# Division step of the WKV mix for the last group: VectorE reciprocal in place of the ScalarE logarithm and exponential

A Trainium2 kernel in raw Bass, reviewed for correctness before it was run.

## The reference

~~~python
import numpy as np
import jax
import jax.numpy as jnp
def _softmax(x, axis=-1):
    return jax.nn.softmax(x, axis=axis)
def _gelu(x):
    return jax.nn.gelu(x, approximate=True)
def _silu(x):
    return jax.nn.silu(x)
def _sigmoid(x):
    return jax.nn.sigmoid(x)
def _layernorm(x, axis=-1, eps=1e-05):
    m = jnp.mean(x, axis=axis, keepdims=True)
    v = jnp.var(x, axis=axis, keepdims=True)
    return (x - m) / jnp.sqrt(v + eps)
def _scatter_add(tgt, idx, src, axis=0):
    return tgt.at[idx].add(src)
def _segment_sum(src, seg, n):
    return jax.ops.segment_sum(src, seg, n)
kernel_name = 'mk_flamingo_gated_d1_seqx_r8_3654a6'
def setup_inputs(seed: int=0):
    np.random.seed(seed)
    _w = jnp.asarray
    def _rec_inputs():
        import jax
        import jax.numpy as jnp
        _rk = jax.random.key(seed)
        x = 0.0001212 + 1 * jax.random.normal(jax.random.fold_in(_rk, 1), (8, 128, 256), jnp.float32)
        _lenS = 128 - jax.random.randint(jax.random.fold_in(_rk, 7), (8,), 0, max(1, 128 // 4) + 1, jnp.int32)
        _lenS2 = 128 - jax.random.randint(jax.random.fold_in(_rk, 8), (8,), 0, max(1, 128 // 4) + 1, jnp.int32)
        _ctx_2048P = jax.random.normal(jax.random.fold_in(_rk, 11), (8, 16, 256), jnp.float32)
        _ctx_2048c = jax.random.dirichlet(jax.random.fold_in(_rk, 511), 0.3 * jnp.ones((16,), jnp.float32), (8, 128))
        _ctx_2048t = jnp.einsum('bsk,bkd->bsd', _ctx_2048c, _ctx_2048P)
        _ctx_2048t = _ctx_2048t * jax.lax.rsqrt(jnp.mean(jnp.square(_ctx_2048t)) + 1e-12) * 0.953939
        ctx_2048 = 0.000173663 + 1.0001 * (_ctx_2048t + 0.3 * jax.random.normal(jax.random.fold_in(_rk, 611), (8, 128, 256), jnp.float32))
        _g = jax.random.normal(jax.random.fold_in(_rk, 9001), (2, 1), jnp.float32)
        _g = jnp.sign(_g) * jnp.maximum(jnp.abs(_g), 1.0) + (_g == 0) * 1.0
        g_xattn = _g[0]
        g_ffn = _g[1]
        return (x, ctx_2048, g_xattn, g_ffn)
    x, ctx_2048, g_xattn, g_ffn = _rec_inputs()
    def _L0_xattn_setup():
        import jax, jax.numpy as jnp
        import numpy as np
        B_DIM, T_DIM, C_DIM = (16, 128, 256)
        def _wkv(w, u, k, v):
            Bn, Tn, Cn = k.shape
            NEG_INF = jnp.float32(-1e+38)
            def step(carry, kv_t):
                p, q, o = carry
                kt, vt = kv_t
                no = jnp.maximum(o, u + kt)
                A = jnp.exp(o - no)
                E = jnp.exp(u + kt - no)
                y = (A * p + E * vt) / (A * q + E)
                no2 = jnp.maximum(w + o, kt)
                A2 = jnp.exp(w + o - no2)
                E2 = jnp.exp(kt - no2)
                return ((A2 * p + E2 * vt, A2 * q + E2, no2), y)
            init = (jnp.zeros((Bn, Cn), k.dtype), jnp.zeros((Bn, Cn), k.dtype), jnp.full((Bn, Cn), NEG_INF, k.dtype))
            kT = jnp.moveaxis(k, 1, 0)
            vT = jnp.moveaxis(v, 1, 0)
            _, yT = jax.lax.scan(step, init, (kT, vT))
            return jnp.moveaxis(yT, 0, 1)
        key = jax.random.key(seed)
        k1, k2, k3, k4 = jax.random.split(key, 4)
        w = -jnp.exp(jax.random.normal(k1, (C_DIM,), jnp.float32))
        u = jax.random.normal(k2, (C_DIM,), jnp.float32)
        k = jax.random.normal(k3, (B_DIM, T_DIM, C_DIM), jnp.float32)
        v = jax.random.normal(k4, (B_DIM, T_DIM, C_DIM), jnp.float32)
        return {'B': B_DIM, 'T': T_DIM, 'C': C_DIM, 'w': w, 'u': u, 'k': k, 'v': v}
    _L0_xattn_all = _L0_xattn_setup()
    _L0_xattn_in = {k: v for k, v in _L0_xattn_all.items() if k in ('w', 'u')}
    del _L0_xattn_all
    def _L0_ffn_setup():
        import jax, jax.numpy as jnp
        import numpy as np
        HIDDEN = 256
        INTER = 1024
        SCALE = 64.0
        def fwht(x):
            orig_shape = x.shape
            n = orig_shape[-1]
            x = x.reshape(-1, n)
            h = 1
            while h < n:
                x = x.reshape(-1, n // (2 * h), 2, h)
                a, b = (x[:, :, 0, :], x[:, :, 1, :])
                x = jnp.stack([a + b, a - b], axis=2).reshape(-1, n)
                h *= 2
            return (x / jnp.sqrt(jnp.asarray(n, x.dtype))).reshape(orig_shape)
        key = jax.random.key(seed)
        ks = jax.random.split(key, 8)
        inp = jax.random.normal(ks[0], (4, 256, HIDDEN), dtype=jnp.float32)
        SU_ug = jnp.where(jax.random.bernoulli(ks[1], 0.5, (HIDDEN,)), 1.0, -1.0).astype(jnp.float32)
        SU_dp = jnp.where(jax.random.bernoulli(ks[2], 0.5, (INTER,)), 1.0, -1.0).astype(jnp.float32)
        Wscale_ug = jax.random.uniform(ks[3], (2 * INTER,), jnp.float32, 0.5, 1.5)
        Wscale_dp = jax.random.uniform(ks[4], (HIDDEN,), jnp.float32, 0.5, 1.5)
        W_up = jax.random.normal(ks[5], (INTER, HIDDEN), dtype=jnp.float32) * 0.02
        W_gate = jax.random.normal(ks[6], (INTER, HIDDEN), dtype=jnp.float32) * 0.02
        W_down = jax.random.normal(ks[7], (HIDDEN, INTER), dtype=jnp.float32) * 0.02
        return {'input': inp, 'SU_ug': SU_ug, 'SU_dp': SU_dp, 'Wscale_ug': Wscale_ug, 'Wscale_dp': Wscale_dp, 'W_up': W_up, 'W_gate': W_gate, 'W_down': W_down}
    _L0_ffn_all = _L0_ffn_setup()
    _L0_ffn_in = {k: v for k, v in _L0_ffn_all.items() if k in ('SU_ug', 'SU_dp', 'Wscale_ug', 'Wscale_dp', 'W_up', 'W_gate', 'W_down')}
    del _L0_ffn_all
    return {'x': x, 'ctx_2048': ctx_2048, 'g_xattn': g_xattn, 'g_ffn': g_ffn, 'L0_xattn_w': _L0_xattn_in['w'], 'L0_xattn_u': _L0_xattn_in['u'], 'L0_ffn_SU_ug': _L0_ffn_in['SU_ug'], 'L0_ffn_SU_dp': _L0_ffn_in['SU_dp'], 'L0_ffn_Wscale_ug': _L0_ffn_in['Wscale_ug'], 'L0_ffn_Wscale_dp': _L0_ffn_in['Wscale_dp'], 'L0_ffn_W_up': _L0_ffn_in['W_up'], 'L0_ffn_W_gate': _L0_ffn_in['W_gate'], 'L0_ffn_W_down': _L0_ffn_in['W_down']}
def reference(x, ctx_2048, g_xattn, g_ffn, L0_xattn_w, L0_xattn_u, L0_ffn_SU_ug, L0_ffn_SU_dp, L0_ffn_Wscale_ug, L0_ffn_Wscale_dp, L0_ffn_W_up, L0_ffn_W_gate, L0_ffn_W_down):
    import jax
    import jax.numpy as jnp
    def _L0_xattn_ref(B, T, C, w, u, k, v):
        import jax, jax.numpy as jnp
        import numpy as np
        B_DIM, T_DIM, C_DIM = (16, 128, 256)
        def _wkv(w, u, k, v):
            Bn, Tn, Cn = k.shape
            NEG_INF = jnp.float32(-1e+38)
            def step(carry, kv_t):
                p, q, o = carry
                kt, vt = kv_t
                no = jnp.maximum(o, u + kt)
                A = jnp.exp(o - no)
                E = jnp.exp(u + kt - no)
                y = (A * p + E * vt) / (A * q + E)
                no2 = jnp.maximum(w + o, kt)
                A2 = jnp.exp(w + o - no2)
                E2 = jnp.exp(kt - no2)
                return ((A2 * p + E2 * vt, A2 * q + E2, no2), y)
            init = (jnp.zeros((Bn, Cn), k.dtype), jnp.zeros((Bn, Cn), k.dtype), jnp.full((Bn, Cn), NEG_INF, k.dtype))
            kT = jnp.moveaxis(k, 1, 0)
            vT = jnp.moveaxis(v, 1, 0)
            _, yT = jax.lax.scan(step, init, (kT, vT))
            return jnp.moveaxis(yT, 0, 1)
        return _wkv(w, u, k, v)
    def _L0_ffn_ref(input, SU_ug, SU_dp, Wscale_ug, Wscale_dp, W_up, W_gate, W_down):
        import jax, jax.numpy as jnp
        import numpy as np
        HIDDEN = 256
        INTER = 1024
        SCALE = 64.0
        def fwht(x):
            orig_shape = x.shape
            n = orig_shape[-1]
            x = x.reshape(-1, n)
            h = 1
            while h < n:
                x = x.reshape(-1, n // (2 * h), 2, h)
                a, b = (x[:, :, 0, :], x[:, :, 1, :])
                x = jnp.stack([a + b, a - b], axis=2).reshape(-1, n)
                h *= 2
            return (x / jnp.sqrt(jnp.asarray(n, x.dtype))).reshape(orig_shape)
        n = SU_ug.shape[0]
        x = input.reshape(-1, n)
        x = fwht(x * SU_ug) / SCALE
        x_up = x @ W_up.T * (Wscale_ug[:INTER] * SCALE)
        x_gate = x @ W_gate.T * (Wscale_ug[INTER:] * SCALE)
        x = jax.nn.silu(x_gate) * x_up
        x = fwht(x * SU_dp) / SCALE
        x = x @ W_down.T * (Wscale_dp * SCALE)
        return x.reshape(input.shape)
    x = x + jnp.tanh(g_xattn[0]) * _L0_xattn_ref(8, 128, 256, L0_xattn_w, L0_xattn_u, _layernorm(x, axis=-1), ctx_2048)
    x = x + jnp.tanh(g_ffn[0]) * _L0_ffn_ref(_layernorm(x, axis=-1), L0_ffn_SU_ug, L0_ffn_SU_dp, L0_ffn_Wscale_ug, L0_ffn_Wscale_dp, L0_ffn_W_up, L0_ffn_W_gate, L0_ffn_W_down)
    return x
_drawn_inputs = setup_inputs
def setup_inputs(seed=0):
    import zlib
    import numpy as np
    out = dict(_drawn_inputs(seed))
    spreads = {}
    factors = {'L0_ffn_Wscale_ug': 4.89, 'L0_ffn_Wscale_dp': 6.726}
    for name, (base, spread) in spreads.items():
        noise = np.random.default_rng([zlib.crc32(name.encode()), seed]).standard_normal(out[name].shape)
        drawn = base * np.exp(spread * noise) if base else spread * noise
        out[name] = jnp.asarray(drawn.astype(out[name].dtype))
    for name, factor in factors.items():
        out[name] = (out[name] * factor).astype(out[name].dtype)
    return out
~~~

## The kernel before

This version passed the check below.

Parts that the change does not touch are left out, as marked.

~~~python
from contextlib import ExitStack
import concourse.bass as bass
from concourse import mybir
F32 = mybir.dt.float32
F32R = mybir.dt.float32r
ALU = mybir.AluOpType
ACT = mybir.ActivationFunctionType
P = 128
NB = 8
C = 256
INTER = 1024
CT = C // P
JT = INTER // P
GB = 2
NG = NB // GB
GT = GB * P
GROUPS = ((0,), (1,), (2,), (3,))
LAST = len(GROUPS) - 1
SLOTS = len(GROUPS) * JT
EPS = 1e-5
C_MAX, C_MIN = 56.0, -50.0
M_NEG, M_POS = 0.45, 0.05
SCALE_DP = INTER ** -0.5
V_W, V_U, V_SUG, V_SDP, V_SUP, V_SGATE, V_WDP = 0, 2, 4, 6, 14, 22, 30
NV = 32
NBANKS = 4
LAG = 5
WHOLE = (0,)
HELD = (0, 1)
RING = 4
NM = JT // 2
SUMMED = (2,3)
LATE = (SLOTS - 1,)
PE_STAGES = {
    -1: [("warm", 18), ("keys", 0), ("center", 0), ("w", 0), ("keys", 1), ("w_rest", 0), ("w", 1), ("w", 2), ("fwht_x", 0),
        ("w_rest", 1), ("fwht", 0), ("w", 3), ("ones", 0), ("w_rest", 2), ("m", 0), ("spread", 0), ("w_rest", 3), ("keys", 2)],
    0: [("keys", 3), ("m", 1)],
    2: [("m", 2)],
    3: [("m", 3)],
    4: [("fwht", 1)],
    5: [("ones", 1)],
    6: [("spread", 1)],
    12: [("fwht", 2)],
    13: [("ones", 2)],
    14: [("spread", 2)],
    19: [("fwht", 3)],
    20: [("ones", 3)],
    22: [("spread", 3)],
}
ACT_STAGES = {
    -1: [("setup", 0), ("decay", 0), ("keys", 0), ("signs", 0), ("recip", 0), ("w_hi", 0), ("w_hi", 1), ("gated", 0), ("w_lo", 0),
        ("keys", 1), ("square", 0), ("w_hi", 2), ("w_hi", 3), ("w_hi", 4), ("w_lo", 1), ("recip", 1), ("f_hi", 0), ("keys", 2),
        ("w_lo", 2), ("w_hi", 5), ("w_lo", 3), ("m_hi", 0), ("keys", 3)],
    0: [("m_hi", 1)],
    1: [("w_hi", 6)],
    2: [("m_hi", 2), ("x_hi", 1)],
    3: [("w_hi", 7), ("m_hi", 3), ("square", 1)],
    6: [("f_hi", 1)],
    7: [("exp_block", (("recip", 2),))],
    11: [("x_hi", 2), ("square", 2)],
    14: [("f_hi", 2), ("exp_block", (("recip", 3),))],
    18: [("x_hi", 3), ("square", 3)],
    22: [("f_hi", 3)],
}
DVE_STAGES = {
    -1: [("stats1", 0), ("setup_rows", 0), ("norm1", 0), ("setup_shift", 0), ("stats1", 1), ("scan_a", 0), ("mix_den", 0), ("norm1", 1),
        ("av", 0), ("scan_av", 0), ("center", 0), ("mix_num", 0), ("estimate", 0), ("newton", 0), ("stats1", 2), ("stats1", 3),
        ("scan_a", 1), ("outs", 0), ("var", 0), ("mix_den", 1), ("f_copy", 0), ("norm1", 2), ("f_scaled", 0), ("norm1", 3), ("f_lo", 0),
        ("fly", 5), ("fly", 7), ("x1", 0), ("av", 1), ("m_lo", 0), ("scan_av", 1)],
    0: [("mix_num", 1), ("m_lo", 1), ("estimate", 1)],
    1: [("newton", 1)],
    2: [("x1", 1), ("w_lo", 4), ("m_lo", 2), ("x_lo", 1), ("w_lo", 6), ("scan_a", 2)],
    4: [("var", 1), ("m_lo", 3), ("f_copy", 1)],
    6: [("f_scaled", 1), ("f_lo", 1), ("mix_den", 2), ("av", 2), ("scan_av", 2), ("mix_num", 2)],
    8: [("estimate", 2)],
    9: [("newton", 2)],
    11: [("x1", 2), ("av", 3), ("x_lo", 2), ("scan_a", 3)],
    12: [("var", 2), ("f_copy", 2)],
    13: [("f_scaled", 2), ("mix_den", 3), ("f_lo", 2)],
    14: [("scan_av", 3), ("error", 3), ("mix_num", 3)],
    16: [("estimate", 3), ("newton", 3)],
    17: [("x1", 3)],
    18: [("x_lo", 3)],
    20: [("f_copy", 3)],
    21: [("var", 3)],
    22: [("f_scaled", 3), ("f_lo", 3)],
}
POOL_STAGES = {
    -1: [("rstd1", 0), ("steps", 0), ("decay", 0), ("rstd1", 1), ("fly", 0), ("error", 0), ("fly", 1), ("fly", 3), ("fly", 2),
        ("fly", 6), ("fly", 4), ("rstd1", 2), ("rstd2", 0), ("rstd1", 3), ("fly", 10), ("fly", 11), ("error", 1), ("w_lo", 5)],
    1: [("sum", 1), ("w_lo", 7), ("rstd2", 1)],
    4: [("error", 2)],
    8: [("sum", 2)],
    10: [("rstd2", 2)],
    15: [("sum", 3)],
    19: [("rstd2", 3)],
}
def stages(table):
    return [item for q in range(-1, SLOTS) for item in table.get(q, [])]
def places(table, name):
    return [g for n, g in stages(table) if n == name]
def group(q):
    return q // JT
def width(q):
    return GT * len(GROUPS[group(q)])
FILLS = []
for q in range(-1, SLOTS):
    if q >= 0:
        FILLS += [("up", q)] if width(q) == GT else [("gate", q), ("up", q)]
    FILLS += [item for item in PE_STAGES.get(q, []) if item[0] in ("m", "w")]
INDEX = {item: n for n, item in enumerate(FILLS)}
HALVES = [item for item in FILLS if item[0] in ("gate", "up")]
FILLED = {item: n + 1 for n, item in enumerate(HALVES)}
W_HI, M_HI = (places(ACT_STAGES, n) for n in ("w_hi", "m_hi"))
W_FULL, W_REST = (places(PE_STAGES, n) for n in ("w", "w_rest"))
X_HI = places(ACT_STAGES, "x_hi")
M_FULL, M_REST = (places(PE_STAGES, n) for n in ("m", "m_rest"))
SHARED = ("norm1", "av", "error", "w_lo", "m_lo", "fly", "x_lo")
ON_DVE = {n: places(DVE_STAGES, n) for n in SHARED}
ON_POOL = {n: places(POOL_STAGES, n) for n in SHARED}
ON_ACT = {n: places(ACT_STAGES, n) for n in SHARED}
def build(nc, x, xt, ct, rows, consts, gates, steps, weights, w_down, out):
    with ExitStack() as stack:
        def sb(name, shape, dt=F32):
            return stack.enter_context(nc.sbuf_tensor(name, shape, dt))
        def bank(name):
            return stack.enter_context(nc.psum_tensor(name, [P, 512], F32))
        def sem(name):
            return stack.enter_context(nc.semaphore(name))
        X = sb("X", [P, NB, C])
        XT = sb("XT", [P, NG, CT, GT])
        V = sb("V", [P, NG, CT, GB, P])
        VR = sb("VR", [CT, P])
        CV = sb("CV", [P, 3 * P + NV])
        GATES = sb("GATES", [P, 2])
        STEP = sb("STEP", [32 + CT, CT, GT])
        STEPR = sb("STEPR", [P, CT, GT], F32R)
        NEGW = sb("NEGW", [CT, P])
        WPLUS = sb("WPLUS", [P, P], F32R)
        TG = sb("TG", [P, 2])
        DEC, DECAY, SUMU, CUR, RATIO, MPOS, NEGM, OUTS = (sb(n, [P, CT]) for n in ("DEC", "DECAY", "SUMU", "CUR", "RATIO", "MPOS", "NEGM", "OUTS"))
        NHALF = sb("NHALF", [P, GB])
        ONES = sb("ONES", [P, P])
        MEAN = sb("MEAN", [P, P], F32R)
        GG = sb("GG", [P, CT, CT, P], F32R)
        AT = sb("AT", [P, CT, CT, P], F32R)
        D0 = sb("D0", [P, CT, GB, P])
        ALPHA = sb("ALPHA", [P, JT])
        WN = sb("WN", [P, 2, JT, C])
        WTH = sb("WTH", [P, 2, JT, CT, P], F32R)
        WTL = sb("WTL", [P, 2, JT, CT, P], F32R)
        DN = sb("DN", [P, JT, C])
        NI = sb("NI", [P, P], F32R)
        DB = sb("DB", [P, JT, C])
        MH = sb("MH", [P, JT, C], F32R)
        ML = sb("ML", [P, JT, C], F32R)
        BS1 = sb("BS1", [P, NB, 6])
        MV1 = sb("MV1", [P, NB, 2])
        VE1, RS1 = (sb(n, [P, NB]) for n in ("VE1", "RS1"))
        EA = sb("EA", [P, NG - len(HELD), CT, GB, P])
        SQ = sb("SQ", [P, CT * GT + 1])
        SP_ = sb("SP_", [P, CT * GT + 1])
        DEN, R0 = (sb(n, [P, 2, CT, GB, P]) for n in ("DEN", "R0"))
        XH = sb("XH", [P, CT, GT], F32R)
        XL = sb("XL", [P, CT, GT], F32R)
        FSQ = sb("FSQ", [P, CT, GT])
        FX_COPY = sb("FXC", [P, CT, GT])
        VE2, RS2 = (sb(n, [P, GB]) for n in ("VE2", "RS2"))
        YS = sb("YS", [P, CT, GB, P])
        AT2 = sb("AT2", [P, CT, CT, P])
        FN = sb("FN", [P, CT, GT])
        FH = sb("FH", [P, NG, CT, GT], F32R)
        FL = sb("FL", [P, NG, CT, GT], F32R)
        S = sb("S", [P, RING * GT])
        H = sb("H", [P, RING * GT])
        HH = sb("HH", [P, JT, 2 * GT], F32R)
        HL = sb("HL", [P, JT, 2 * GT], F32R)
        UG = [bank(f"UG{i}") for i in range(NBANKS)]
        OD = bank("OD")
        KZ = bank("KZ")
        FX = bank("FX")
        VB = bank("VB")
        HAD, IDENT, HN, VT = CV[:, 0:P], CV[:, P:2 * P], CV[:, 2 * P:3 * P], CV[:, 3 * P:3 * P + NV]
        x_in = [sem(f"x{i}_in") for i in range(3)]
        xt_in = [sem(f"xt{i}_in") for i in range(3)]
        ctx_in = [sem(f"ctx{i}_in") for i in range(3)]
        const_in, gate_in, row_in, step_in, stored = (sem(n) for n in ("const_in", "gate_in", "row_in", "step_in", "stored"))
        down_in = [sem(f"down{h}_in") for h in range(2)]
        w_in = {(m, h): sem(f"w{m}{h}_in") for m in range(2) for h in range(2)}
        step_clear, plus_clear, pads, d_clear, half, ones_set = (sem(n) for n in (
            "step_clear", "plus_clear", "pads", "d_clear", "half", "ones_set"))
        tanh_gate, decay_low, decay_exp, c_ready, m_ready, ratio_ready, decay_set, alpha, outs = (sem(n) for n in (
            "tanh_gate", "decay_low", "decay_exp", "c_ready", "m_ready", "ratio_ready", "decay_set", "alpha", "outs"))
        signs, wplus, steps_r, centers, at_ready = (sem(n) for n in (
            "signs", "wplus", "steps_r", "centers", "at_ready"))
        filled, m_full, m_hi, m_left, w_full, w_hi, w_left, ni_ready = (sem(n) for n in (
            "filled", "m_full", "m_hi", "m_left", "w_full", "w_hi", "w_left", "ni_ready"))
        by_dve, by_pool, by_act = ({n: sem(f"{n}_{e}") for n in SHARED} for e in ("dve", "pool", "act"))
        stats1, mv1, ve1, rstd1, k_turned, a_ready = (sem(n) for n in ("stats1", "mv1", "ve1", "rstd1", "k_turned", "a_ready"))
        scanned_a, scanned_v, den_ready, av_ready, num_ready = (sem(n) for n in ("scanned_a", "scanned_v", "den_ready", "av_ready", "num_ready"))
        ln_ready, r0_ready, y0_ready, y_ready = (sem(n) for n in ("ln_ready", "r0_ready", "y0_ready", "y_ready"))
        x1_ready, x_hi, f_full, squared, summed, v_full, v_eps, rstd2, spread, at2_ready = (sem(n) for n in (
            "x1_ready", "x_hi", "f_full", "squared", "summed", "v_full", "v_eps", "rstd2", "spread", "at2_ready"))
        f_copied, f_scaled, f_hi, f_lo = (sem(n) for n in ("f_copied", "f_scaled", "f_hi", "f_lo"))
        silu_ready, h_ready, h_hi, h_lo, h_lo_late, down_full, out_ready = (sem(n) for n in (
            "silu_ready", "h_ready", "h_hi", "h_lo", "h_lo_late", "down_full", "out_ready"))
        def arrival(g):
            return min(g, 2)
        def total(g, t):
            if g == LAST:
                return (OD, KZ)[(g + t) % 2][:, 0:GT * len(GROUPS[g])]
            return (OD, KZ)[g % 2][:, t * GT:(t + 1) * GT]
        def fill(item):
            return UG[INDEX[item] % NBANKS]
        def ring(tile, q):
            n, places = width(q), RING * GT // width(q)
            return tile[:, q % places * n:(q % places + 1) * n]
        def before(q):
            if width(q) == GT:
                return q - RING
            return q - 3 + q % 2 if q < LAST * JT + 2 else q - 2
        def gate_part(q):
            return fill(("up", q))[:, 0:GT] if width(q) == GT else fill(("gate", q))[:, :]
        def up_part(q):
            return fill(("up", q))[:, GT:2 * GT] if width(q) == GT else fill(("up", q))[:, :]
        def wait_bank_free(eng, item):
            n = INDEX[item] - NBANKS
            if n >= 0:
                kind, k = FILLS[n]
                if kind == "up":
                    eng.wait_ge(h_ready, k + 1)
                elif kind == "gate":
                    eng.wait_ge(silu_ready, k + 1)
                else:
                    wait_shared(eng, kind + "_lo", k)
        def wait_shared(eng, name, *items):
            for on, done in ((ON_DVE, by_dve), (ON_POOL, by_pool), (ON_ACT, by_act)):
                counts = [on[name].index(n) + 1 for n in items if n in on[name]]
                if counts:
                    eng.wait_ge(done[name], max(counts))
        def w_part(tile, n):
            m, j = n % 2, 2 * (n // 2)
            return tile[:, m, j:j + 2, :, :].rearrange("p j t q -> p (j t q)")
        def n_part(n):
            return WN[:, n % 2, 2 * (n // 2):2 * (n // 2) + 2, :].rearrange("p j c -> p (j c)")
        def m_part(tile, a):
            return tile[:, 2 * a:2 * a + 2, :].rearrange("p j c -> p (j c)")
        def exps(g):
            if g in HELD:
                return OD[:, :].rearrange("p (t b q) -> p t b q", t=CT, b=GB)
            return EA[:, g - len(HELD), :, :, :]
        def values(g):
            if g in HELD:
                return OD[:, :].rearrange("p (t b q) -> p t b q", t=CT, b=GB)
            return V[:, g, :, :, :]
        def mixed(g):
            return YS[:, :, :, :] if g == 0 else values(g)
        def states(tile):
            return tile[:, 0:CT * GT].rearrange("p (t b q) -> p t b q", t=CT, b=GB)
        def lanes(tile):
            return tile.rearrange("p t b q -> p (t b) q")
        def normalise(eng, g, done):
            eng.wait_ge(rstd1, g + 1)
            for b in range(GB):
                n = GB * g + b
                i = eng.tensor_scalar(X[:, n, :], X[:, n, :], MV1[:, n, 0:1], RS1[:, n:n + 1], ALU.subtract, ALU.mult)
            i.then_inc(done, 1)
        def multiply_values(eng, g, done):
            eng.wait_ge(ctx_in[arrival(g)], 16)
            if g in HELD:
                eng.wait_ge(den_ready, g + 1)
            else:
                eng.wait_ge(a_ready, g + 1)
            eng.tensor_tensor(lanes(values(g)), lanes(exps(g)), lanes(V[:, g, :, :, :]), ALU.mult).then_inc(done, 1)
        def reciprocal_error(eng, g, done):
            eng.wait_ge(r0_ready, g + 1)
            eng.tensor_tensor(lanes(DEN[:, g % 2, :, :, :]), lanes(DEN[:, g % 2, :, :, :]), lanes(R0[:, g % 2, :, :, :]), ALU.mult).then_inc(done, 1)
        def split_weight(eng, n, done):
            eng.wait_ge(w_hi, W_HI.index(n) + 1)
            src = fill(("w", n))[:, :] if n in W_FULL else n_part(n)
            eng.tensor_tensor(w_part(WTL, n), src, w_part(WTH, n).bitcast(F32), ALU.subtract).then_inc(done, 1)
        def split_x1(eng, g, done):
            eng.wait_ge(x_hi, X_HI.index(g) + 1)
            if X_HI.index(g):
                eng.wait_ge(f_full, g)
            eng.tensor_tensor(XL[:, :, :], XT[:, g, :, :], XH[:, :, :].bitcast(F32), ALU.subtract).then_inc(done, 1)
        def fly(eng, n, done):
            level, h, sign = n // 4, n // 2 % 2, n % 2
# ... lines 289 to 304 left out
        def wait_rest_of_h(eng, q):
            if q in LATE:
                eng.wait_ge(h_lo_late, LATE.index(q) + 1)
            else:
                eng.wait_ge(h_lo, q + 1)
# ... lines 310 to 352 left out
        def _(pool):
# ... lines 354 to 362 left out
            def stage(name, g):
# ... lines 364 to 374 left out
                elif name == "decay":
                    pool.wait_ge(d_clear, 2)
                    pool.wait_ge(decay_exp, 1)
                    for t in range(CT):
                        pool.tensor_scalar(D0[:, t, :, 1:P], D0[:, t, :, 1:P], DECAY[:, t:t + 1], None, ALU.mult).then_inc(decay_set, 1)
                elif name == "fly":
                    fly(pool, g, by_pool["fly"])
# ... lines 382 to 385 left out
                elif name == "av":
                    multiply_values(pool, g, by_pool["av"])
                elif name == "error":
                    reciprocal_error(pool, g, by_pool["error"])
                elif name == "x_lo":
                    split_x1(pool, g, by_pool["x_lo"])
# ... lines 392 to 406 left out
        def _(act):
            def stage(name, g):
# ... lines 409 to 427 left out
                elif name == "keys":
# ... lines 429 to 431 left out
                    elif g in HELD:
                        act.wait_ge(y_ready if g == 1 else x1_ready, g)
                    for t in range(CT):
                        i = act.activation(exps(g)[:, t, :, :], KZ[:, t * GT:(t + 1) * GT].rearrange("p (b q) -> p b q", b=GB),
                                           ACT.Exp, bias=NEGM[:, t:t + 1])
                    i.then_inc(a_ready, 1)
                elif name == "recip":
                    act.wait_ge(den_ready, g + 1)
                    if g > 1:
                        act.wait_ge(y0_ready, g - 1)
                        wait_shared(act, "error", g - 2)
                    act.activation(R0[:, g % 2, :, :, :], DEN[:, g % 2, :, :, :], ACT.Ln).then_inc(ln_ready, 1)
                    act.wait_ge(ln_ready, g + 1)
                    act.activation(R0[:, g % 2, :, :, :], R0[:, g % 2, :, :, :], ACT.Exp, scale=-1.0).then_inc(r0_ready, 1)
                elif name == "exp_block":
                    act.preload_act_table_set("natural_log_exp_and_others")
                    for part in g:
                        stage(*part)
                    act.preload_act_table_set("silu_and_others")
                elif name == "w_hi":
                    if g in W_FULL:
                        act.wait_ge(w_full, W_FULL.index(g) + 1)
                        src = fill(("w", g))[:, :]
                    else:
# ... lines 456 to 458 left out
                elif name == "w_lo":
                    act.wait_ge(w_left, W_REST.index(g) + 1)
                    act.activation(w_part(WTL, g), fill(("w", g))[:, :], ACT.Copy).then_inc(by_act["w_lo"], 1)
                elif name == "m_hi":
                    act.wait_ge(m_full, M_FULL.index(g) + 1)
                    act.activation(m_part(MH, g), fill(("m", g))[:, :], ACT.Copy).then_inc(m_hi, 1)
                elif name == "m_lo":
                    act.wait_ge(m_left, M_REST.index(g) + 1)
                    act.activation(m_part(ML, g), fill(("m", g))[:, :], ACT.Copy).then_inc(by_act["m_lo"], 1)
                elif name == "x_hi":
                    act.wait_ge(x1_ready, g + 1)
                    if X_HI.index(g):
                        act.wait_ge(f_full, g)
                    act.activation(XH[:, :, :], XT[:, g, :, :], ACT.Copy).then_inc(x_hi, 1)
# ... lines 473 to 482 left out
                elif name == "gated":
                    act.wait_ge(at_ready, CT)
                    act.wait_ge(tanh_gate, 1)
                    act.activation(AT2[:, :, :, :], AT[:, :, :, :].bitcast(F32), ACT.Copy, scale=TG[:, 0:1]).then_inc(at2_ready, 1)
                elif name == "f_hi":
                    for t in range(CT):
                        act.wait_ge(f_scaled, CT * g + t + 1)
                        act.activation(FH[:, g, t, :], FN[:, t, :], ACT.Copy).then_inc(f_hi, 1)
            def hi(q):
                n = width(q)
# ... lines 493 to 511 left out
        def _(dve):
            def setup_rows():
                dve.wait_ge(row_in, 16)
                dve.tensor_scalar(NEGW[:, :], VR[:, :], 0.0, -1.0, ALU.max, ALU.mult).then_inc(wplus, 1)
                dve.wait_ge(wplus, 1)
                dve.wait_ge(plus_clear, 1)
                dve.tensor_copy(WPLUS[0:CT, :], NEGW[:, :]).then_inc(wplus, 1)
                dve.wait_ge(const_in, 16)
                dve.tensor_scalar(DEC[:, :], VT[:, V_W:V_W + CT], 0.0, None, ALU.min).then_inc(decay_low, 1)
                dve.wait_ge(wplus, 2)
                dve.tensor_tensor(WPLUS[32:32 + CT, :], NEGW[:, :], WPLUS[0:CT, :].bitcast(F32), ALU.subtract).then_inc(wplus, 1)
            def setup_shift():
                dve.wait_ge(const_in, 16)
                dve.tensor_scalar(SUMU[:, :], VT[:, V_W:V_W + CT], 0.0, None, ALU.max).then_inc(c_ready, 1)
                dve.wait_ge(c_ready, 1)
                dve.tensor_tensor(SUMU[:, :], SUMU[:, :], VT[:, V_U:V_U + CT], ALU.add).then_inc(c_ready, 1)
                dve.wait_ge(c_ready, 2)
                dve.tensor_scalar(CUR[:, :], SUMU[:, :], C_MAX, C_MIN, ALU.min, ALU.max).then_inc(c_ready, 1)
                dve.wait_ge(c_ready, 3)
                dve.tensor_scalar(MPOS[:, :], CUR[:, :], 0.0, -M_POS, ALU.max, ALU.mult).then_inc(m_ready, 1)
                dve.wait_ge(m_ready, 1)
                dve.scalar_tensor_tensor(out=NEGM[:, :], in0=CUR[:, :], scalar=-M_NEG, in1=MPOS[:, :], op0=ALU.mult, op1=ALU.add).then_inc(m_ready, 1)
                dve.scalar_tensor_tensor(out=ALPHA[:, :], in0=VT[:, V_SUP:V_SUP + JT], scalar=SCALE_DP, in1=VT[:, V_SDP:V_SDP + JT],
                                         op0=ALU.mult, op1=ALU.mult).then_inc(alpha, 1)
            def scan(tile, g, steps, done):
                dve.tensor_tensor_scan(tile[:, 1:CT * GT + 1], D0[:, :, :, :].rearrange("p t b q -> p (t b q)"), steps,
                                       0.0, ALU.mult, ALU.add).then_inc(done, 1)
                dve.wait_ge(done, 2 * g + 1)
                dve.memset(tile[:, P:CT * GT:P], 0.0).then_inc(done, 1)
            def stage(name, g):
                if name == "setup_rows":
                    setup_rows()
                elif name == "setup_shift":
                    setup_shift()
                elif name == "outs":
                    dve.wait_ge(const_in, 16)
                    dve.wait_ge(tanh_gate, 2)
                    dve.tensor_scalar(OUTS[:, :], VT[:, V_WDP:V_WDP + CT], TG[:, 1:2], None, ALU.mult).then_inc(outs, 1)
                elif name == "center":
                    dve.wait_ge(centers, 1)
                    for o in range(CT):
                        dve.tensor_tensor(AT[:, o, :, :], GG[:, o, :, :].bitcast(F32),
                                          FX[:, o * P:(o + 1) * P].unsqueeze(1).broadcast_to([P, CT, P]), ALU.subtract).then_inc(at_ready, 1)
                elif name == "stats1":
                    dve.wait_ge(x_in[arrival(g)], 16)
                    for n in range(GB * g, GB * (g + 1)):
                        dve.bn_stats(BS1[:, n, :], X[:, n, :]).then_inc(stats1, 1)
                    dve.wait_ge(stats1, (g + 1) * GB)
                    for n in range(GB * g, GB * (g + 1)):
                        i = dve.bn_aggr(MV1[:, n, :], BS1[:, n, :])
                    i.then_inc(mv1, 1)
                elif name == "norm1":
                    normalise(dve, g, by_dve["norm1"])
                elif name == "av":
                    multiply_values(dve, g, by_dve["av"])
                elif name == "scan_a":
                    dve.wait_ge(decay_set, CT)
                    dve.wait_ge(pads, 2)
                    if g:
                        dve.wait_ge(den_ready, g)
                    dve.wait_ge(a_ready, g + 1)
                    scan(SQ, g, OD[:, :] if g in HELD else exps(g).rearrange("p t b q -> p (t b q)"), scanned_a)
                elif name == "scan_av":
                    dve.wait_ge(decay_set, CT)
                    dve.wait_ge(pads, 2)
                    if g:
                        dve.wait_ge(num_ready, g)
                    wait_shared(dve, "av", g)
                    scan(SP_, g, OD[:, :] if g in HELD else values(g).rearrange("p t b q -> p (t b q)"), scanned_v)
                elif name == "mix_den":
                    if g == 0:
                        dve.wait_ge(ratio_ready, 1)
                    elif g > 1:
                        dve.wait_ge(y_ready, g - 1)
                    dve.wait_ge(scanned_a, 2 * (g + 1))
                    for t in range(CT):
                        i = dve.scalar_tensor_tensor(out=DEN[:, g % 2, t, :, :], in0=exps(g)[:, t, :, :], scalar=RATIO[:, t:t + 1],
                                                     in1=states(SQ)[:, t, :, :], op0=ALU.mult, op1=ALU.add)
                    i.then_inc(den_ready, 1)
                elif name == "mix_num":
                    dve.wait_ge(scanned_v, 2 * (g + 1))
                    num = values(g)
                    for t in range(CT):
                        i = dve.scalar_tensor_tensor(out=num[:, t, :, :], in0=num[:, t, :, :], scalar=RATIO[:, t:t + 1],
                                                     in1=states(SP_)[:, t, :, :], op0=ALU.mult, op1=ALU.add)
                    i.then_inc(num_ready, 1)
                elif name == "error":
                    reciprocal_error(dve, g, by_dve["error"])
                elif name == "estimate":
                    dve.wait_ge(r0_ready, g + 1)
                    dve.wait_ge(num_ready, g + 1)
                    dve.tensor_tensor(lanes(values(g)), lanes(values(g)), lanes(R0[:, g % 2, :, :, :]), ALU.mult).then_inc(y0_ready, 1)
                elif name == "newton":
                    wait_shared(dve, "error", g)
                    dve.wait_ge(y0_ready, g + 1)
                    dve.scalar_tensor_tensor(out=lanes(mixed(g)), in0=lanes(DEN[:, g % 2, :, :, :]), scalar=2.0, in1=lanes(values(g)),
                                             op0=ALU.subtract, op1=ALU.mult).then_inc(y_ready, 1)
                elif name == "x1":
                    dve.wait_ge(y_ready, g + 1)
                    dve.wait_ge(tanh_gate, 1)
                    dve.wait_ge(xt_in[arrival(g)], 16)
                    if g == 0:
                        dve.wait_ge(f_full, 1)
                    xg = XT[:, g, :, :].rearrange("p t (b q) -> p (t b) q", q=P)
                    dve.scalar_tensor_tensor(out=xg, in0=lanes(mixed(g)), scalar=TG[:, 0:1], in1=xg, op0=ALU.mult, op1=ALU.add).then_inc(x1_ready, 1)
                elif name == "x_lo":
                    split_x1(dve, g, by_dve["x_lo"])
                elif name == "f_copy":
                    dve.wait_ge(squared, CT + g)
                    if g:
                        dve.wait_ge(f_scaled, CT * g)
                    dve.tensor_copy(FX_COPY[:, :, :], FX[:, :].rearrange("p (t n) -> p t n", t=CT)).then_inc(f_copied, 1)
                elif name == "var":
                    dve.wait_ge(v_full, g + 1)
                    if g:
                        dve.wait_ge(rstd2, g)
                    dve.tensor_scalar(VE2[:, :], VB[:, 0:GB], EPS * C, None, ALU.add).then_inc(v_eps, 1)
                elif name == "f_scaled":
                    dve.wait_ge(f_copied, g + 1)
                    dve.wait_ge(spread, g + 1)
                    if g:
                        dve.wait_ge(f_hi, CT * g)
                        dve.wait_ge(f_lo, g)
                    for t in range(CT):
                        dve.tensor_tensor(FN[:, t, :], FX_COPY[:, t, :], VB[:, GT:2 * GT], ALU.mult).then_inc(f_scaled, 1)
                elif name == "f_lo":
                    dve.wait_ge(f_hi, CT * (g + 1))
                    dve.tensor_tensor(FL[:, g, :, :], FN[:, :, :], FH[:, g, :, :].bitcast(F32), ALU.subtract).then_inc(f_lo, 1)
                elif name == "fly":
                    fly(dve, g, by_dve["fly"])
                elif name == "w_lo":
                    split_weight(dve, g, by_dve["w_lo"])
                elif name == "m_lo":
                    dve.wait_ge(m_hi, M_HI.index(g) + 1)
                    dve.tensor_tensor(m_part(ML, g), fill(("m", g))[:, :], m_part(MH, g).bitcast(F32), ALU.subtract).then_inc(by_dve["m_lo"], 1)
            def out_of(g, t):
                xg = XT[:, GROUPS[g][0]:GROUPS[g][-1] + 1, t, :]
                dve.wait_ge(down_full, g + 1 if g < LAST else LAST + 1 + t)
                dve.scalar_tensor_tensor(out=xg, in0=total(g, t).rearrange("p (g n) -> p g n", n=GT), scalar=OUTS[:, t:t + 1], in1=xg,
                                         op0=ALU.mult, op1=ALU.add).then_inc(out_ready, 1)
            def hidden(q):
                j, n = q % JT, width(q)
                dve.wait_ge(silu_ready, q + 1)
                if n > GT:
                    dve.wait_ge(filled, FILLED["up", q])
                if q == 0:
                    dve.wait_ge(alpha, 1)
                    dve.wait_ge(outs, 1)
                if before(q) >= 0:
                    dve.wait_ge(h_lo, before(q) + 1)
                dve.scalar_tensor_tensor(out=ring(H, q), in0=ring(S, q), scalar=ALPHA[:, j:j + 1], in1=up_part(q),
                                         op0=ALU.mult, op1=ALU.mult).then_inc(h_ready, 1)
            for q in range(-1, SLOTS):
                if q >= JT + LAG and (q - LAG) % JT == 0:
                    for t in range(CT):
                        out_of((q - LAG) // JT - 1, t)
                if q >= 0:
                    hidden(q)
                for name, g in DVE_STAGES.get(q, []):
                    stage(name, g)
            for q in LATE:
                rest_of_h(dve, q, h_lo_late)
            for t in range(CT):
                out_of(LAST, t)
        @block.tensor
        def _(pe):
            def stage(name, g):
                if name == "keys":
                    if g == 0:
                        pe.wait_ge(const_in, 16)
                    else:
                        pe.wait_ge(a_ready, g)
                    wait_shared(pe, "norm1", g)
                    for t in range(CT):
                        for b in range(GB):
                            pe.matmul(KZ[:, t * GT + b * P:t * GT + (b + 1) * P], X[:, GB * g + b, t * P:(t + 1) * P], IDENT, is_transpose=True,
# ... lines 688 to 718 left out
                elif name == "m_rest":
                    pe.wait_ge(m_hi, M_HI.index(g) + 1)
                    pe.wait_ge(ni_ready, 1)
                    pe.matmul(fill(("m", g))[:, :], NI[:, :], m_part(MH, g), start=False, stop=True, skip_group_check=True).then_inc(m_left, 1)
# ... lines 723 to 731 left out
                elif name == "w_rest":
                    pe.wait_ge(w_hi, W_HI.index(g) + 1)
                    pe.wait_ge(ni_ready, 1)
                    pe.matmul(fill(("w", g))[:, :], NI[:, :], w_part(WTH, g), start=False, stop=True, skip_group_check=True).then_inc(w_left, 1)
# ... lines 736 to 742 left out
                elif name == "fwht":
# ... lines 744 to 746 left out
                    if g == 0:
                        pe.wait_ge(at2_ready, 1)
                        pe.wait_ge(y_ready, 1)
                        for t in range(CT):
                            for o in range(CT):
# ... lines 752 to 759 left out
                    else:
                        pe.wait_ge(x_hi, X_HI.index(g) + 1)
                        for n, part in enumerate((XH, XL)):
                            if n:
# ... lines 764 to 789 left out
            def up(q):
# ... lines 791 to 798 left out
                if fresh:
                    pe.wait_ge(w_hi, max(W_HI.index(j), W_HI.index(j + 1)) + 1)
                def product(m, w, f, t, start, stop):
                    dst = gate_part(q) if m == 0 else up_part(q)
                    return pe.matmul(dst.rearrange("p (g n) -> p g n", n=GT), w[:, m, j, t, :], f[:, chunks, t, :],
                                     start=start, stop=stop, skip_group_check=True)
                if n == GT:
                    for t in range(CT):
                        if j == 0:
                            pe.wait_ge(f_hi, CT * GROUPS[g][-1] + t + 1)
                        for m in range(2):
                            product(m, WTH, FH, t, t == m == 0, False)
# ... lines 811 to 821 left out
                else:
                    for m in range(2):
                        if m:
                            wait_bank_free(pe, ("up", q))
                        if j == 0 and m == 0:
                            pe.wait_ge(f_hi, CT * (GROUPS[g][-1] + 1))
                        for w, f in ((WTH, FH), (WTL, FH), (WTH, FL)):
                            if j == 0 and m == 0 and f is FL:
# ... lines 830 to 877 left out
def kernel(**inputs):
# ... lines 879 to 886 left out
    steps = np.kron(np.eye(CT, dtype=np.float32), np.tile(np.arange(P, dtype=np.float32), GB))
# ... lines 888 to 903 left out
    args = [nc.dram_tensor(n, a.shape, F32, kind="ExternalInput").ap() for n, a in arrays.items()]
    out = nc.dram_tensor("out_0", (P, NG, CT, GT), F32, kind="ExternalOutput").ap()
# ... lines 906 to 909 left out
~~~

## The change

For group 3, the change computes the reciprocal of the WKV denominator with VectorE's `reciprocal` instead of the Ln/Exp pair on ScalarE. This removes the second `exp_block`, with its two activation table switches, from the middle of the SiLU stream. Because the VectorE reciprocal needs no Newton correction, `error`, `estimate` and `newton` for that group shrink to one `inverse` and one `divided`. Groups 0 to 2 keep the old path.

~~~diff
--- before.py
+++ after.py
@@ -26,8 +26,9 @@
 NBANKS = 4
 LAG = 5
 WHOLE = (0,)
 HELD = (0, 1)
+INVERTED = (3,)
 RING = 4
 NM = JT // 2
 SUMMED = (2,3)
 LATE = (SLOTS - 1,)
@@ -57,9 +58,9 @@
     3: [("w_hi", 7), ("m_hi", 3), ("square", 1)],
     6: [("f_hi", 1)],
     7: [("exp_block", (("recip", 2),))],
     11: [("x_hi", 2), ("square", 2)],
-    14: [("f_hi", 2), ("exp_block", (("recip", 3),))],
+    14: [("f_hi", 2)],
     18: [("x_hi", 3), ("square", 3)],
     22: [("f_hi", 3)],
 }
 DVE_STAGES = {
@@ -76,10 +77,10 @@
     9: [("newton", 2)],
     11: [("x1", 2), ("av", 3), ("x_lo", 2), ("scan_a", 3)],
     12: [("var", 2), ("f_copy", 2)],
     13: [("f_scaled", 2), ("mix_den", 3), ("f_lo", 2)],
-    14: [("scan_av", 3), ("error", 3), ("mix_num", 3)],
-    16: [("estimate", 3), ("newton", 3)],
+    14: [("scan_av", 3), ("inverse", 3), ("mix_num", 3)],
+    16: [("divided", 3)],
     17: [("x1", 3)],
     18: [("x_lo", 3)],
     20: [("f_copy", 3)],
     21: [("var", 3)],
@@ -197,9 +198,9 @@
             "filled", "m_full", "m_hi", "m_left", "w_full", "w_hi", "w_left", "ni_ready"))
         by_dve, by_pool, by_act = ({n: sem(f"{n}_{e}") for n in SHARED} for e in ("dve", "pool", "act"))
         stats1, mv1, ve1, rstd1, k_turned, a_ready = (sem(n) for n in ("stats1", "mv1", "ve1", "rstd1", "k_turned", "a_ready"))
         scanned_a, scanned_v, den_ready, av_ready, num_ready = (sem(n) for n in ("scanned_a", "scanned_v", "den_ready", "av_ready", "num_ready"))
-        ln_ready, r0_ready, y0_ready, y_ready = (sem(n) for n in ("ln_ready", "r0_ready", "y0_ready", "y_ready"))
+        ln_ready, r0_ready, y0_ready, y_ready, inverted = (sem(n) for n in ("ln_ready", "r0_ready", "y0_ready", "y_ready", "inverted"))
         x1_ready, x_hi, f_full, squared, summed, v_full, v_eps, rstd2, spread, at2_ready = (sem(n) for n in (
             "x1_ready", "x_hi", "f_full", "squared", "summed", "v_full", "v_eps", "rstd2", "spread", "at2_ready"))
         f_copied, f_scaled, f_hi, f_lo = (sem(n) for n in ("f_copied", "f_scaled", "f_hi", "f_lo"))
         silu_ready, h_ready, h_hi, h_lo, h_lo_late, down_full, out_ready = (sem(n) for n in (
@@ -596,8 +597,17 @@
                                                      in1=states(SP_)[:, t, :, :], op0=ALU.mult, op1=ALU.add)
                     i.then_inc(num_ready, 1)
                 elif name == "error":
                     reciprocal_error(dve, g, by_dve["error"])
+                elif name == "inverse":
+                    dve.wait_ge(den_ready, g + 1)
+                    if g > 1:
+                        dve.wait_ge(y0_ready, g - 1)
+                    dve.reciprocal(R0[:, g % 2, :, :, :], DEN[:, g % 2, :, :, :]).then_inc(inverted, 1)
+                elif name == "divided":
+                    dve.wait_ge(inverted, INVERTED.index(g) + 1)
+                    dve.wait_ge(num_ready, g + 1)
+                    dve.tensor_tensor(lanes(mixed(g)), lanes(values(g)), lanes(R0[:, g % 2, :, :, :]), ALU.mult).then_inc(y_ready, 1)
                 elif name == "estimate":
                     dve.wait_ge(r0_ready, g + 1)
                     dve.wait_ge(num_ready, g + 1)
                     dve.tensor_tensor(lanes(values(g)), lanes(values(g)), lanes(R0[:, g % 2, :, :, :]), ALU.mult).then_inc(y0_ready, 1)
~~~

## The check

The check is the build for the chip, then a run in the instruction-level simulator with its race detector on. The run must end, and the outputs must be finite and agree with the reference within bounds. The ways it can end:

A. it passes
B. a data race: two accesses to the same memory (SBUF, PSUM or DRAM) that nothing orders, a PSUM bank conflict among them
C. a semaphore race: a wait that different increments can meet, or an increment or clear that is not ordered with a wait and can change what the wait sees
D. deadlock or hang: instructions wait on each other for ever, whether the build finds the cycle, the simulator stops, or the run times out
E. NaN or inf turns up in an output or on the way
F. wrong values: finite, but they differ from the reference by more than the check allows
G. a read of memory that was never written or still holds another tile's data, or an access out of bounds
H. the build refuses the kernel: no space, an operand or instruction that the hardware rules do not allow, or a check of the builder such as low-precision accumulation
I. the chip stops the program with an error

## The review, before the run

**R0[:, 1].** `inverse` for group 3 overwrites the slot that group 1 used.
- Its writer was ScalarE `recip` 1. VectorE passed `r0_ready` 2 in `estimate` 1.
- Its readers were `estimate` 1 and the Pool's `error` 1. The first is covered by `dve.wait_ge(y0_ready, g - 1)`, that is 2.
- The new stage drops the old `wait_shared(act, "error", g - 2)`. However, `newton` 1 ran `wait_shared(dve, "error", g)` on this same engine. `mix_den` 3 then waited for `y_ready` 2. The Pool's read is ordered.

**DEN[:, 1].** `mix_den` 3 writes it and `inverse` waits for `den_ready` 4. Nothing rewrites it afterwards, since `error` 3 is gone. Safe.

**V[:, 3].** `mix_num` 3 raises `num_ready` to 4 and `divided` waits for that. The in-place product uses identical access patterns for input and output. `x1` 3 waits for `y_ready` 4. Safe.

**Counts.**
- `inverted` gets one increment, and `INVERTED.index(3) + 1` is 1.
- `y_ready` gets three increments from `newton` 0 to 2 and one from `divided`, in program order, so 4 in all.
- `y0_ready`, `r0_ready` and `ln_ready` now end at 3. The visible waits on them ask for at most 3.
- `ON_DVE["error"]` becomes empty and `ON_POOL["error"]` is [0, 1, 2]. Every remaining `wait_shared` on "error" finds its entry.
- One more semaphore brings the visible total to about 106, under the 256 on the core, of which some are reserved.

**Deadlock.** Everything `inverse` waits for was issued earlier on VectorE. ScalarE loses waits and gains none. Safe.

**Tables.** The block at slot 7 restores `silu_and_others`. Only SiLU, Copy and the squares are expected after it.

**Build.** `reciprocal` gets a [128, 2, 2, 128] pattern where the neighbouring VectorE operations use `lanes`. Three free dimensions fit a 4-D operand, and the data is contiguous fp32 in SBUF. The risk is small.

**Numerics.** DEN is positive, because the old path took its Ln. The reciprocal is therefore finite, and likely accurate enough without a correction. Its magnitude is not the concern. Its sign is.

**Sign.** The removed `newton` computes `in0=lanes(DEN...)`, `scalar=2.0`, `op0=ALU.subtract`, `op1=ALU.mult`. By then DEN holds d·r0, about 1, and the values hold y0 = num·r0. The result is (d·r0 − 2)·y0, about −1·y0. A Newton step that yields +y would need 2 − d·r0. The old path therefore hands on the negated quotient.

The operand order is confirmed by `normalise`. There, `ALU.subtract, ALU.mult` with MV1 and RS1 must give (x − mean)·rstd.

The earlier version passed, so the minus is absorbed elsewhere, either in the sign of `TG[:, 0:1]` or in the sign of the loaded values. The lines shown do not say which. Both places are common to all groups. `x1` uses `scalar=TG[:, 0:1]` for every g. Group 0 goes through AT2, which is scaled by the same TG column.

The new `divided` computes `values * R0`, which is +y0. For group 3 this is the opposite sign from what the old path produced. Nothing else in the diff changes a sign for group 3: `x1` is untouched, and so are TG and V.

The result for batches 6 and 7 is x − tanh(g)·y instead of x + tanh(g)·y. `setup_inputs` forces |g_xattn| ≥ 1, so |tanh| ≥ 0.76 and the error is at least 1.52·|y|. At the first time step p = q = 0, so y equals the context value, with a spread near 1. Errors of that size fill a quarter of x1 and also enter the FFN through the second layer norm. No reasonable tolerance covers that, and all values stay finite.

The place that deserves the least trust is `divided`, read against the sign convention of `newton`.

Chances: A 6%, B 2%, C 1%, D 1%, E 1%, F 85%, G 1%, H 3%, I 0%.

Forecast: F

## The result

The version gave wrong values.

~~~text
output 0 (8, 128, 256): relative error 5.925e-01 (under 2e-2 is asked for); farthest at (7, 39, 7): 17.6680908203125 for -35.60276412963867
~~~

## The repair

A later version passed the same check. Against the failing version:

~~~diff
--- before.py
+++ after.py
@@ -600,19 +600,20 @@
                     reciprocal_error(dve, g, by_dve["error"])
                 elif name == "inverse":
                     dve.wait_ge(den_ready, g + 1)
                     if g > 1:
                         dve.wait_ge(y0_ready, g - 1)
                     dve.reciprocal(R0[:, g % 2, :, :, :], DEN[:, g % 2, :, :, :]).then_inc(inverted, 1)
                 elif name == "divided":
                     dve.wait_ge(inverted, INVERTED.index(g) + 1)
                     dve.wait_ge(num_ready, g + 1)
-                    dve.tensor_tensor(lanes(mixed(g)), lanes(values(g)), lanes(R0[:, g % 2, :, :, :]), ALU.mult).then_inc(y_ready, 1)
+                    dve.scalar_tensor_tensor(out=lanes(mixed(g)), in0=lanes(values(g)), scalar=-1.0, in1=lanes(R0[:, g % 2, :, :, :]),
+                                             op0=ALU.mult, op1=ALU.mult).then_inc(y_ready, 1)
                 elif name == "estimate":
                     dve.wait_ge(r0_ready, g + 1)
                     dve.wait_ge(num_ready, g + 1)
                     dve.tensor_tensor(lanes(values(g)), lanes(values(g)), lanes(R0[:, g % 2, :, :, :]), ALU.mult).then_inc(y0_ready, 1)
                 elif name == "newton":
                     wait_shared(dve, "error", g)
                     dve.wait_ge(y0_ready, g + 1)
                     dve.scalar_tensor_tensor(out=lanes(mixed(g)), in0=lanes(DEN[:, g % 2, :, :, :]), scalar=2.0, in1=lanes(values(g)),
                                              op0=ALU.subtract, op1=ALU.mult).then_inc(y_ready, 1)
~~~

## Why

**The fault.** The new stage for group 3 leaves out a minus sign that the replaced stages produced. The old path ended in `newton`: `in0=lanes(DEN[:, g % 2, :, :, :]), scalar=2.0, in1=lanes(values(g))` with `op0=ALU.subtract, op1=ALU.mult`. At that point `error` had turned DEN into d·r0, and `estimate` had turned the values into y0 = num·r0. The instruction yields (d·r0 − 2)·y0.

With r0 close to 1/d this is (1 − 2)·y0 = −y0. A Newton step that kept the sign would multiply by 2 − d·r0. So `newton` refines the quotient and also negates it.

The operand order has a witness in `normalise`, where `ALU.subtract, ALU.mult` must give (x − mean)·rstd.

The failing version routes group 3 through `inverse` and `divided`. The latter computes `lanes(values(g)), lanes(R0[:, g % 2, :, :, :]), ALU.mult`, which is +num/d. Groups 0 to 2 still go through `newton` and deliver −num/d.

The consumer `x1` is the same for every group: `in0=lanes(mixed(g)), scalar=TG[:, 0:1], in1=xg, op0=ALU.mult, op1=ALU.add`. Since the earlier version passed, a second minus must act on this term somewhere, most likely in TG or in the loaded values. For group 3 that second minus now stands alone, so x − tanh(g)·y is formed instead of x + tanh(g)·y.

**From there to the message.** Group 3 holds batches 6 and 7, and the farthest element is at `(7, 39, 7)`, in batch 7. The error there is about 53.3.

The residual term alone cannot reach that. It errs by 2·|tanh(g)·y|, and y is a weighted average of context values with positive weights. The wrong x1 also passes through the second layer norm into the gated FFN, which must account for most of the difference at that element. The values stay finite because only a sign changed.

**The repair.** It replaces one instruction. `divided` becomes a `scalar_tensor_tensor` with `scalar=-1.0`, computing (values · −1)·R0 = −num/d, the convention of `newton`. The rest of the shown diff is context.

It is a cure: the stage now hands on the quantity its consumer expects. The waits, the semaphore `inverted`, the slot of R0 and the `reciprocal` call are the same in both versions, and the repaired one passes. That clears the ordering, the counts, the operand shape and the accuracy of the uncorrected reciprocal of blame for this failure.

**Not settled.** The lines shown do not say whether the second minus sits in TG or in the values. No intermediate tensor was printed, and the result line gives only one relative error and the farthest element, so the errors of batches 0 to 5 are not known. That the other batches agree is an inference from the code.

## On a chip

Yes: the instruction itself computes the wrong sign, so a chip would also give finite wrong values for batches 6 and 7, and nothing in the change would make it raise an error. This rests on the code alone; no run on a chip is shown.

## The review in hindsight

The forecast was right, in letter and in cause. The deciding step was to evaluate the removed instruction instead of reading its name: "The result is (d·r0 − 2)·y0, about −1·y0." Setting that beside `divided` as +y0, and noting that nothing else in the diff changes a sign for group 3, left only a sign error. Checking the operand order against `normalise` made it unlikely that `ALU.subtract` takes its operands the other way round. That witness is a `tensor_scalar` and `newton` is a `scalar_tensor_tensor`, so it is support and not proof; the `scalar=-1.0` of the repair confirms the sign.

One step was weaker than its wording. "Both places are common to all groups" is supported for TG by the `x1` line, but the code that prepares the context values is left out, so for V it was an assumption. The repair bears it out: one minus in `divided` is all that group 3 needed.

## What to carry to other kernels

When a multi-step computation is replaced by a direct one, work out the old sequence with its operand order and numbers, and compare the sign and scale it handed on, not only its name. A reciprocal correction written as (d·r − 2)·y returns the negated quotient, and its consumers may rely on that. Take particular care when only some groups move to the new path, since the shared consumer can then receive two conventions.
